# A change to a kernel

A Trainium2 kernel in raw Bass. Each change is traced through the code before it is run; then its result is given, and at the end why.

## The inputs

The reference program's inputs, by name, type and shape:

~~~text
x: float32 [4, 512, 256]
ctx_1024: float32 [4, 1601, 256]
L0_attn_Wq: float32 [256, 1024]
L0_attn_Wk: float32 [256, 1024]
L0_attn_Wv: float32 [256, 1024]
L0_attn_Wo: float32 [1024, 256]
L0_attn_bo: float32 [256]
L0_attn_rel_pos_bias: float32 [16, 256]
L0_xattn_Wq: float32 [256, 256]
L0_xattn_bq: float32 [256]
L0_xattn_Wkv: float32 [512, 256]
L0_xattn_bkv: float32 [512]
L0_xattn_q_gamma: float32 [16]
L0_xattn_k_gamma: float32 [16]
L0_ffn_classifier_weight: float32 [40, 256]
L0_ffn_e_score_correction_bias: float32 [40]
L0_ffn_gate_up_proj: float32 [40, 256, 256]
L0_ffn_down_proj: float32 [32, 256, 128]
~~~

## The kernel

This version passes the check below. Parts that the changes do not touch are left out, as marked.

~~~python
import math
from collections import namedtuple
from contextlib import ExitStack
import concourse.bass as bass
from concourse import mybir
F32 = mybir.dt.float32
F32R = mybir.dt.float32r
I32 = mybir.dt.int32
ALU = mybir.AluOpType
ACT = mybir.ActivationFunctionType
AX = mybir.AxisListType
P = 128
B, T, D = 4, 512, 256
# ... lines 14 to 21 left out
M_KEYS = 1601
# ... lines 23 to 44 left out
def rsqrt(dve, chain, out, x, tmp, done=None):
    chain.then_wait(dve.tensor_scalar(out.bitcast(I32), x.bitcast(I32), -0.5, float(RSQRT_MAGIC),
                                      ALU.mult, ALU.add))
    for step in range(3):
# ... lines 49 to 53 left out
        if step == 2 and done is not None:
# ... lines 55 to 57 left out
def layernorm(dve, chain, out, x, tiles, stats, mean_var, var, rstd, tmp, done=None):
# ... lines 59 to 66 left out
    for t in range(tiles):
        last = dve.tensor_scalar(out[:, t, :], x[:, t, :], mean_var[:, t, 0:1], rstd[:, t:t + 1],
                                 ALU.subtract, ALU.mult)
        if done is not None and t % TT == TT - 1:
            last.then_inc(done, 1)
    return last
def self_attention(nc, held, x, wq, wk, wv, wo, bo, bias_rev, ext_scratch, x1, rows, slots):
    STEPS = PAIRS * TT
    LAG_T = 2
    LAG_PV = 4
    SLOTS = 6
# ... lines 78 to 98 left out
    def fills_of(s):
        b, i = divmod(s, STEPS)
        return [(kind, b + ahead, n) for kind, ahead, n in FILLS.get(i, ()) if 0 <= b + ahead < B]
# ... lines 102 to 110 left out
    with ExitStack() as ctx:
# ... lines 112 to 132 left out
        probs = sb("probs", [P, SLOTS, T])
# ... lines 134 to 206 left out
        def value_step(s):
            pair, at = divmod(s - LAG_PV - (TT - 1), TT)
# ... lines 209 to 261 left out
        def run_gpsimd(pool):
# ... lines 263 to 269 left out
            for s in range(STEPS * B):
                b, i = divmod(s, STEPS)
                for t in (2 * s, 2 * s + 1):
# ... lines 273 to 275 left out
                    pool.tensor_scalar(probs[:, t % SLOTS, 0:w], probs[:, t % SLOTS, 0:w],
# ... lines 277 to 281 left out
        def run_tensor(pe):
            def product(out, parts, chunks):
                n = 0
                for c in range(chunks):
                    (a_hi, a_lo), (b_hi, b_lo) = parts(c)
                    for u, v in ((a_hi, b_hi), (a_hi, b_lo), (a_lo, b_hi)):
                        last = pe.matmul(out, u, v, start=(n == 0), stop=(n == 3 * chunks - 1))
                        n += 1
                return last
            def fill(this):
# ... lines 292 to 300 left out
                elif kind in ("q", "k"):
# ... lines 302 to 308 left out
                elif kind == "v":
# ... lines 310 to 345 left out
            def turn(t):
# ... lines 347 to 350 left out
                for k in range(r + 1):
                    last = pe.transpose(ptr[t % 2][:, k * P:(k + 1) * P],
                                        probs[:, t % SLOTS, k * P:(k + 1) * P], ident[:])
                last.then_inc(pt_psum, 1)
            def times_v(pair):
                b, p = divmod(pair, PAIRS)
                pe.wait_ge(pt_even, TT * (pair + 1))
                pe.wait_ge(pt_odd, TT * (pair + 1))
                if pair >= 1:
                    pe.wait_ge(ot_ready, pair)
                wait_out(pe, fill_at["v", b, TT * (p // 4) + TT - 1])
                for k in range(TT):
                    for a in range(2):
                        h = 2 * p + a
                        last = pe.matmul(po[a * DH:(a + 1) * DH, k * P:T],
                                         v_sb[:, k, h * DH:(h + 1) * DH],
                                         pt[:, pt_at(h, k, k):pt_at(h, k, TT)],
                                         start=(k == 0), stop=(k == TT - 1))
                last.then_inc(o_psum, 1)
            pe.wait_ge(ident_ready, 1)
            for s in range(FIRST, LAST):
# ... lines 372 to 378 left out
                if value_step(s) is not None:
                    times_v(value_step(s))
        def run_scalar(act):
            def high(this):
# ... lines 383 to 390 left out
                elif kind == "v":
# ... lines 392 to 399 left out
            def exps(t):
# ... lines 401 to 403 left out
                act.activation(probs[:, t % SLOTS, 0:w], probs[:, t % SLOTS, 0:w], ACT.Exp,
# ... lines 405 to 426 left out
        def run_vector(dve, first_halves, first_norm):
# ... lines 428 to 448 left out
            def biased(t):
# ... lines 450 to 453 left out
                if t >= SLOTS:
                    dve.wait_ge(pt_psum, t - SLOTS + 1)
                dve.wait_ge(s_psum, t + 3 if r == 0 else t + 1)
                dve.tensor_tensor_reduce(out=probs[:, t % SLOTS, 0:w], in0=scores_at(t),
# ... lines 458 to 467 left out
            def norm_x(batch, n):
# ... lines 469 to 472 left out
                elif n == TT:
# ... lines 474 to 479 left out
                elif n <= TT + 3:
                    newton()
                elif n <= 2 * TT + 3:
# ... lines 483 to 494 left out
            for n, (r, hi, lo) in enumerate(zip(raw, w_hi, w_lo)):
                if n == 1:
                    for this in fills_of(FIRST):
                        low(this)
                dve.wait_ge(w_hi_done, n + 1)
                dve.tensor_tensor(lo[:].rearrange("p c n -> p (c n)"), r,
                                  hi[:].rearrange("p c n -> p (c n)").bitcast(F32),
                                  ALU.subtract).then_inc(w_ready, 1)
            for s in range(FIRST + 1, LAST):
                b, i = divmod(s, STEPS)
                if 0 <= s < STEPS * B:
                    biased(2 * s)
                    biased(2 * s + 1)
                if 0 <= s - LAG_T < STEPS * B:
                    t = 2 * (s - LAG_T)
                    h, r, w = tile_of(t)
                    dve.wait_ge(pt_psum, t + 1)
                    if t // (2 * TT) >= 2:
                        dve.wait_ge(o_psum, t // (2 * TT) - 1)
                    dve.tensor_copy(pt_blocks(h, r), turned(t)).then_inc(pt_even, 1)
                if 0 <= s < STEPS * B:
                    dve.wait_ge(exp_ready, 2 * s + 2)
                    dve.reciprocal(recip[:, 2 * i:2 * i + 2], sums[:, 2 * i:2 * i + 2]
                                   ).then_inc(recip_ready, 1)
                for this in fills_of(s):
                    low(this)
                if value_step(s) is not None:
                    pair = value_step(s)
                    if pair >= OUTS:
                        dve.wait_ge(fill_psum, fill_at["y", (pair - OUTS) // PAIRS, TT - 1] + 1)
                    dve.wait_ge(o_psum, pair + 1)
                    dve.tensor_copy(ot[:, pair % OUTS, :], po[:]).then_inc(ot_ready, 1)
                if s == HALVES_AT:
                    first_halves(dve)
                if s == NORM_AT:
                    first_norm(dve)
                if 0 <= b < B - 1 and 0 <= i - NORM_X_AT < 2 * TT + 4:
                    norm_x(b + 1, i - NORM_X_AT)
        def weights_used(eng):
            eng.wait_ge(fill_psum, fill_at["k", B - 1, PAIRS - 1] + 1)
        def finished(eng):
            eng.wait_ge(fill_psum, len(what))
            eng.wait_ge(fill_out, dve_out[-1])
            eng.wait_ge(x1_out, 16 * B)
            eng.wait_ge(filled, 16 * (STEPS * B + 1 + TOP_K * TILES // 2))
        def psum_left(eng):
            eng.wait_ge(fill_out, dve_out[-1])
        return Programs(run_sync, run_gpsimd, run_tensor, run_scalar, run_vector), weights_used, finished, psum_left
def cross_attention(nc, held, finished, psum_left, x1, ctx_t, wq_t, bq, wkv_t, bkv, q_gamma, k_gamma, x2, cls_t, score_bias, rows,
                    picked, sent):
    SAFE = 40.0
    ROWS = 2 * XD
    QUADS = H // 4
    KT = -(-M_KEYS // P)
    GROUPS = [(0, 4), (4, 8), (8, 12), (12, KT)]
# ... lines 550 to 555 stand in the diff
    SPAN = 402
    SPAN_AT = [0, 400, 800, M_KEYS - SPAN]
    PLAN = [("kv", 0), ("kv", 1), ("kv", 2), ("kv", 3), ("o", 0), ("x", 0), ("x", 1), ("kv", 4),
            ("q", 0), ("q", 1), ("kv", 5), None, ("kv", 6), ("kt", 0), ("kt", 1), ("kv", 7),
            ("kt", 2), ("o", 0), ("kv", 8), ("kt", 3), ("kv", 9), ("kv", 10), ("kv", 11), ("kv", 12),
            ("qt", 0), ("qt", 1), ("qt", 2), ("qt", 3), ("kt", 4), ("kt", 5), ("o", 0), ("kt", 6),
            ("kt", 7), ("kt", 8), ("kt", 9), ("kt", 10), ("kt", 11), ("kt", 12), ("qt", 4), ("qt", 5),
            ("qt", 6), ("qt", 7), None, ("o", 0), None, None, None, None, None, None, None, None]
    RMS_AT = [4, 16, 23, 26]
    NORM_K_AT = [7, 8, 9, 10, 19, 20, 21, 22, 26, 27, 28, 29, 30]
    SPLIT_AFTER = 3
    CUTS = -(-KT // 2)
    CUT_AT = {4: 2, 6: 3, 12: 4, 17: 5, 21: 6}
    CUT_NEXT_AT = {31: 0, 33: 1}
    SQUARE_Q_AT = 10
    RMS_Q_AT = 11
    NORM_Q_AT = 14
    GAIN_Q_AT = 15
    CUT_Q_AT = [16, 29]
    LOAD_AT = {5: 4, 7: 5, 13: 6}
    LOAD_NEXT_AT = {18: 0, 22: 1, 32: 2, 34: 3}
    LOAD_X_AT = 15
    STORE_AT = 6
    NORM_X_AT = 44
    O_AT = 4
    PRO_BANKS = [6, 7, 0, 1, 2, 3, 4, 5]
    ROUTED = B - 1
    ROUTE = {(B - 2, 42): ("rx", 0, 0), (B - 2, 44): ("rx", 0, 1), (B - 2, 45): ("rl", 0, 0),
             (B - 2, 51): ("rk", 0, 0), (B - 1, 6): ("rx", 1, 0), (B - 1, 7): ("rx", 1, 1),
             (B - 1, 10): ("rl", 1, 0), (B - 1, 19): ("rk", 1, 0), (B - 1, 22): ("rx", 2, 0),
             (B - 1, 23): ("rx", 2, 1), (B - 1, 26): ("rl", 2, 0), (B - 1, 32): ("rk", 2, 0)}
    ROUTE_CONSTS_AT = (B - 2, 36)
    ROUTE_LOADS_AT = (B - 2, 30)
    ROUTE_LOAD_AT = {(B - 2, 30): 0, (B - 2, 32): 1, (B - 1, 16): 2}
    ROUTE_NORM_AT = {(B - 2, 38): 0, (B - 1, 1): 1, (B - 1, 17): 2}
    ROUTE_EXP_AT = {(B - 2, 48): 0, (B - 1, 12): 1, (B - 1, 28): 2}
    ROUTE_STORE_AT = {(B - 1, 5): 0, (B - 1, 20): 1, (B - 1, 36): 2}
    SEND_FROM = 2
    SEND_LAG = 3
    SENDS_IN_16 = 24
    WEIGHTS_AT = (B - 1, 21)
    MORE_CONSTS_AT = (B - 2, 44)
    HUGE = 3.0e38
    FAR = 1.0e6
    def rows_of(c):
        return min(P, M_KEYS - c * P)
    def quad(j):
        b, r = divmod(j, SLOTS)
        return b, r // KT, r % KT, rows_of(r % KT)
    def slots_of(b):
        return range(O_AT + 1) if b == B else range(SLOTS)
    def step_of(b, s):
        if (b, s) in ROUTE:
            return ROUTE[b, s]
        step = PLAN[s]
        if step is None or step[0] == "o" and not (b >= 0 and b * SLOTS + s > KT):
            return None
# ... lines 613 to 630 stand in the diff
            if kind in ("kt", "qt") or b < 0 and kind in ("x", "kv"):
                n_act += 1
            else:
                n_dve += 1
# ... lines 635 to 640 stand in the diff
        def sb(name, shape, dt=F32):
            return ctx.enter_context(nc.sbuf_tensor("xa_" + name, shape, dt))
        def sem(name):
            return held.enter_context(nc.semaphore("xa_" + name))
        maxima = sb("maxima", [P, H, TT, 2])
        wkv_hi = sb("wkv_hi", [P, KD, 2 * D], F32R)
        wkv_lo = sb("wkv_lo", [P, KD, 2 * D], F32R)
        x_sb = sb("x", [P, TT, D])
        raw = [sb(f"raw{i}", [P, KD, 2 * P]) for i in range(2)]
        ct_hi = [sb(f"ct_hi{i}", [P, KD, 2 * P], F32R) for i in range(2)]
        ct_lo = [sb(f"ct_lo{i}", [P, KD, 2 * P], F32R) for i in range(2)]
        xn = sb("xn", [P, TT, D])
        wq_sb = sb("wq", [P, KD, D])
        bq_row = sb("bq", [P, D])
        bkv_row = sb("bkv", [P, 2 * D])
        gammas = sb("gammas", [P, 2, XD])
        gain = sb("gain", [P, XD])
        bound = sb("bound", [P, 1])
        unsafe = sb("unsafe", [P, 1], I32)
        ident = sb("ident", [P, P])
        ones = sb("ones", [P, P], F32R)
        stats = sb("stats", [P, TT, 6])
        mean_var = sb("mean_var", [P, TT, 2])
        var = sb("var", [P, TT])
        rstd = sb("rstd", [P, TT])
        tmp = sb("tmp", [P, TT])
        xt = sb("xt", [P, KD, T])
        place_i = sb("place_i", [P, ROUTED * TT, TOP_K], I32)
        k_area = sb("k_area", [P, 14, D])
        qb = sb("qb", [P, 2, TT, D // 2])
        q_lo = sb("q_lo", [P, TT, D], F32R)
        k_aug, v_one = [None, None], [None, None]
        v_one[0] = sb("v_one0", [P, KT, H, XD + 1])
        k_tok = [sb(f"k_tok{i}", [P, H, ROWS], F32R) for i in range(TURNED)]
        kb = [k_area[:, 0:4, :], k_area[:, 4:8, :], k_area[:, 8:9, :]]
        sq = k_area[:, 9:14, :]
        k_aug[0] = sb("k_aug0", [P, QUADS, M_KEYS + 1], F32R)
        k_aug[1] = sb("k_aug1", [P, QUADS, M_KEYS + 1], F32R)
        q_aug = [sb(f"q_aug{i}", [P, Q_RING, T], F32R) for i in range(2)]
        v_one[1] = sb("v_one1", [P, KT, H, XD + 1])
        probs = sb("probs", [P, RING, 2, T])
        q_shift = sb("q_shift", [P, QUADS, T], F32R)
        o_sb = sb("o", [P, T])
        o_norm = sb("o_norm", [P, TT, 4, XD])
        rec = sb("rec", [P, TT, 4])
        square_sum = [sb(f"square_sum{i}", [P, 4 * H]) for i in range(2)]
        rms = [sb(f"rms{i}", [P, 4 * H]) for i in range(4)]
        rms_q = sb("rms_q", [P, TT * H])
        rms_tmp = [sb(f"rms_tmp{i}", [P, 4 * H]) for i in range(2)]
        q_hi = xt[:].rearrange("p c t -> p (c t)").rearrange("p (t d) -> p t d", t=TT).bitcast(F32R)
        q_heads = qb[:].rearrange("p a t (h d) -> p (a t h) d", d=XD)
        packed_area = k_area[:].rearrange("p n d -> p (n d)")[:, 0:ROUTED * TT * ROW]
        packed = packed_area.rearrange("p (t w) -> p t w", w=ROW)
        meta = packed[:, :, D:].rearrange("p t (a k) -> p t a k", k=TOP_K)
        xr = [xn[:], qb[:].rearrange("p a t d -> p (a t d)").rearrange("p (t d) -> p t d", t=TT), xn[:]]
# ... lines 696 to 718 left out
        banks = ctx.enter_context(nc.psum_tensor("xa_banks", [P, 8, 512], F32))
# ... lines 720 to 753 left out
        pv_done = sem("pv_done")
        o_ready = sem("o_ready")
# ... lines 756 to 770 left out
        def sq_at(c):
            return 4 if c == KT - 1 else c % 4
# ... lines 773 to 798 left out
        def run_sync(sp, first_weights):
# ... lines 800 to 803 left out
            for b in range(-1, B + 1):
                nb = b + 1
                for s in slots_of(b):
# ... lines 807 to 823 left out
                    if (b, s) in ROUTE_LOAD_AT:
# ... lines 825 to 828 left out
                        elif r == 1:
# ... lines 830 to 833 left out
                    if (b, s) == WEIGHTS_AT:
                        sp.wait_ge(pv_done, (B - 1) * SLOTS)
# ... lines 836 to 840 left out
        def run_gpsimd(pool, more_consts):
            chain = Chain(pool, pool_chain)
            def cut(batch, g):
# ... lines 844 to 846 left out
                pool.wait_ge(prep_psum, fill_of(before_b, "kv", min(2 * before_g + 1, KT - 1)) + 1)
# ... lines 848 to 851 left out
            def square_k(batch, c):
                m, g, i = rows_of(c), c // 4, c % 4
                pool.wait_ge(k_out, batch * KT + c + 1)
                if i == 0 and c < KT - 1 and batch * 4 + g >= 1:
# ... lines 856 to 858 left out
            def norm_k(batch, c):
# ... lines 860 to 864 left out
                pool.wait_ge(kn_ready, batch * KT + c + 1)
            def split_k(batch, c):
                m, g, i = rows_of(c), c // 4, c % 4
                slot = (batch * KT + c) % TURNED
                if c >= TURNED:
                    pool.wait_ge(prep_psum, fill_of(batch, "kt", c - TURNED) + 1)
                elif batch >= 1:
                    pool.wait_ge(prep_psum, fill_of(batch - 1, "kt", KT + c - TURNED) + 1)
# ... lines 873 to 898 left out
            def route_consts():
                pool.wait_ge(prep_psum, fill_of(B - 1, "kt", KT - 1) + 1)
# ... lines 901 to 932 left out
            for b in range(-1, B + 1):
                nb = b + 1
                for s in slots_of(b):
                    step = step_of(b, s)
                    if step is not None and step[0] == "o":
                        g = (b * SLOTS + s) // KT - 1
                        if g == QUADS * B - 1:
                            continue
# ... lines 941 to 955 left out
                    if b == B - 1 and s >= SEND_FROM:
                        pool.wait_ge(pv_done, b * SLOTS + s - SEND_LAG + 1)
# ... lines 958 to 960 left out
                    if nb >= B:
                        continue
                    if nb >= 1 and step is not None and step[0] == "kv":
# ... lines 964 to 968 left out
                    if nb == 0:
                        continue
                    if s + SPLIT_AFTER < SLOTS and (PLAN[s + SPLIT_AFTER] or ("", 0))[0] == "kt":
# ... lines 972 to 983 left out
        def run_tensor(pe):
# ... lines 985 to 994 left out
            def turn_k(batch, c, bank):
                m = rows_of(c)
                pe.wait_ge(k_tok_ready, batch * KT + c + 1)
                for g in range(QUADS):
                    last = pe.transpose(banks[:, bank, g * P:g * P + m],
                                        k_tok[(batch * KT + c) % TURNED][0:m, 4 * g:4 * g + 4, :]
# ... lines 1001 to 1004 left out
                pe.wait_ge(xn_ready, batch + 1)
                for t in range(TT):
                    last = pe.transpose(banks[:, bank, t * P:(t + 1) * P],
                                        xn[:, t, c * P:(c + 1) * P], ident[:])
                return last
            def project_q(batch, half, bank):
                wait_out(pe, fill_of(batch, "x", 1))
                if batch == 0:
                    pe.wait_ge(w_in, 80)
                for i in range(2):
                    t = 2 * half + i
                    for c in range(KD):
                        last = pe.matmul(banks[:, bank, i * D:(i + 1) * D],
                                         xt[:, c, t * P:(t + 1) * P], wq_sb[:, c, :],
                                         start=(c == 0), stop=(c == KD - 1))
                return last
            def turn_q(batch, n, bank):
                half, g, part = n // 4, n // 2 % 2, (q_hi, q_lo)[n % 2]
                pe.wait_ge(q_tok_ready, 2 * batch + half + 1)
                for t in range(TT):
                    last = pe.transpose(banks[:, bank, t * P:(t + 1) * P],
                                        part[:, t, g * P:(g + 1) * P].bitcast(F32), ident[:])
                return last
            def turn_heads(group, bank):
                for t in range(TT):
                    last = pe.transpose(banks[:, bank, t * P:(t + 1) * P],
                                        o_sb[:, t * P:(t + 1) * P], ident[:])
                return last
            def turn_row(r, c, bank):
                pe.wait_ge(xr_ready, r + 1)
                for t in range(TT):
                    last = pe.transpose(banks[:, bank, t * P:(t + 1) * P],
                                        packed[:, TT * r + t, c * P:(c + 1) * P], ident[:])
                return last
            def classify(r, bank):
                wait_out(pe, fill_at[next(at for at, step in ROUTE.items() if step == ("rx", r, 1))])
                pe.wait_ge(router_in, 32)
                for t in range(TT):
                    for c in range(KD):
                        last = pe.matmul(banks[:, bank, t * E_ALL:(t + 1) * E_ALL],
                                         xt[:, c, t * P:(t + 1) * P], cls[:, c, :],
                                         start=(c == 0), stop=(c == KD - 1))
                return last
            def rank(r, bank):
                pe.wait_ge(mask_ready, r + 1)
                pe.wait_ge(route_const, 1)
                pe.matmul(banks[:, bank, 0:TT * E_ALL], earlier_r, mask.rearrange("p t e -> p (t e)"),
                          start=True, stop=False)
                return pe.matmul(banks[:, bank, 0:TT * E_ALL], ones_r, counted[r % 2][:, 0:TT * E_ALL],
                                 start=False, stop=True)
            def prepare(b, s):
                step = step_of(b, s)
                if step is None:
                    return
                kind, i = step[0:2]
# ... lines 1060 to 1068 stand in the diff
                    last = turn_k(b + 1, i, bank_at[f])
                elif kind == "x":
                    last = turn_x(b + 1, i, bank_at[f])
                elif kind == "q":
                    last = project_q(b + 1, i, bank_at[f])
                elif kind == "qt":
                    last = turn_q(b + 1, i, bank_at[f])
                elif kind == "rx":
                    last = turn_row(i, step[2], bank_at[f])
                elif kind == "rl":
                    last = classify(i, bank_at[f])
                elif kind == "rk":
                    last = rank(i, bank_at[f])
                else:
                    last = turn_heads((b * SLOTS + s) // KT - 1, bank_at[f])
                last.then_inc(prep_psum, 1)
            def scores(j, shifted):
                b, g, c, m = quad(j)
                n = 2 * j
                if n >= 2:
                    pe.wait_ge(probs_ready, n - 1)
                parts = [q_aug[0][:, (4 * b + g) % Q_RING, :], q_aug[1][:, (4 * b + g) % Q_RING, :]]
                if shifted:
                    parts.append(q_shift[:, g, :])
                for k, q in enumerate(parts):
                    for i in range(4):
                        rows = slice(ROWS * i, ROWS * (i + 1))
                        keys = (ones[rows, 0:m] if k == 2
                                else k_aug[b % 2][rows, g, c * P:c * P + m])
                        last = pe.matmul(banks[0:m, 2 * ((n + i // 2) % 3) + i % 2, :], keys, q[rows, :],
                                         start=(k == 0), stop=(k == len(parts) - 1))
                        if i % 2 == 1 and k == len(parts) - 1:
                            last.then_inc(s_psum, 1)
            def times_v(j):
                b, g, c, m = quad(j)
                group = j // KT
                pe.wait_ge(probs_ready, 2 * j + 2)
                if c == 0:
                    if group >= 2:
                        pe.wait_ge(o_ready, group - 1)
                    if left_by[group] is not None:
                        wait_out(pe, left_by[group])
                for i in range(4):
                    last = pe.matmul(banks[32 * i:32 * i + XD + 1, 6 + group % 2, :],
                                     v_one[b % 2][0:m, c, 4 * g + i, :],
                                     probs[0:m, (2 * j + i // 2) % RING, i % 2, :],
                                     start=(c == 0), stop=(c == KT - 1))
                last.then_inc(pv_done, 1)
            def largest(b):
                if b >= 1:
                    pe.wait_ge(probs_ready, 2 * SLOTS * b)
                for n in range(2 * H * TT):
                    h, t, half = n // (2 * TT), n // 2 % TT, n % 2
                    count = 2 * H * TT * b + n
                    if count >= 2:
                        pe.wait_ge(max_ready, count - 1)
                    rows = slice(ROWS * (h % 4), ROWS * (h % 4 + 1))
                    for i in range(2):
                        at = SPAN_AT[2 * half + i]
                        for k in range(2):
                            last = pe.matmul(banks[:, 2 * (n % 2) + i, 0:SPAN],
                                             q_aug[k][rows, (4 * b + h // 4) % Q_RING, t * P:(t + 1) * P],
                                             k_aug[b % 2][rows, h // 4, at:at + SPAN],
                                             start=(k == 0), stop=(k == 1))
                    last.then_inc(max_psum, 1)
                for t in range(TT):
                    pe.wait_ge(shift_tok_ready, TT * b + t + 1)
                    if TT * b + t >= 2:
                        pe.wait_ge(shift_ready, TT * b + t - 1)
                    for g in range(QUADS):
                        last = pe.transpose(banks[:, 4 + t % 2, g * P:(g + 1) * P],
                                            k_tok[t % 2][:, 4 * g:4 * g + 4, :]
                                            .bitcast(F32).rearrange("p h d -> p (h d)"), ident[:])
                    last.then_inc(shift_psum, 1)
                pe.wait_ge(shift_ready, TT * (b + 1))
            def run(b, shifted):
                for s in slots_of(b):
# ... lines 1146 to 1154 stand in the diff
            run(-1, False)
            pe.wait_ge(const_ready, 3)
            pe.wait_ge(gain_done, 1)
            risk = pe.value_load(unsafe[0:1, 0:1], min_val=0, max_val=1)
            with pe.If(risk > 0):
                for b in range(B):
                    wait_out(pe, prepared[b])
                    largest(b)
                    run(b, True)
            with pe.Else():
                for b in range(B):
                    wait_out(pe, prepared[b])
                    run(b, False)
            run(B, False)
        def run_scalar(act):
            act.wait_ge(wkv_in, 16)
            act.activation(wkv_hi[:], wkv_raw, ACT.Copy).then_inc(wkv_hi_done, 1)
            for g in range(2):
                act.wait_ge(ctx_in[g], 16)
                act.activation(ct_hi[g][:], raw[g][:], ACT.Copy).then_inc(ct0_hi_done, 1)
            finished(act)
            def evacuate(b, s):
                step = step_of(b, s)
                if step is None or not (step[0] in ("kt", "qt") or b < 0 and step[0] in ("x", "kv")):
                    return
                kind, i = step[0:2]
                nb, f = b + 1, fill_at[b, s]
                act.wait_ge(prep_psum, f + 1)
                if kind == "kv":
                    m = rows_of(i)
                    act.wait_ge(k_out, i + 1)
                    act.activation(v_one[0][0:m, i, :, 0:XD],
                                   banks[0:m, bank_at[f], D:2 * D].rearrange("p (h d) -> p h d", h=H), ACT.Copy
                                   ).then_inc(prep_out_act, 1)
                    return
                if kind == "kt":
                    m = rows_of(i)
                    act.activation(k_aug[nb % 2][:, :, i * P:i * P + m],
                                   banks[:, bank_at[f], :].rearrange("p (g k) -> p g k", g=QUADS)
                                   [:, :, 0:m], ACT.Copy).then_inc(prep_out_act, 1)
                elif kind == "x":
                    act.activation(xt[:, i, :], banks[:, bank_at[f], :], ACT.Copy
                                   ).then_inc(prep_out_act, 1)
                else:
                    act.activation(q_aug[i % 2][:, (4 * nb + i // 2) % Q_RING, :],
                                   banks[:, bank_at[f], :], ACT.Copy).then_inc(prep_out_act, 1)
            def high_first(s):
                step = step_of(-1, s)
                if step is not None and step[0] == "kv":
                    c = step[1]
                    m, g, i = rows_of(c), c // 4, c % 4
                    act.wait_ge(k_out, c + 1)
                    if i == 0 and 1 <= g < 3:
                        act.wait_ge(rms_ready, g)
                    act.activation(sq[0:m, sq_at(c), :], kb[KB_OF[g]][0:m, i, :], ACT.Square
                                   ).then_inc(sq_ready, 1)
                if s + SPLIT_AFTER < SLOTS and (PLAN[s + SPLIT_AFTER] or ("", 0))[0] == "kt":
# ... lines 1212 to 1239 left out
            for b in range(-1, B):
                for s in slots_of(b):
                    if b < 0 and step_of(b, s) is not None and step_of(b, s)[0] == "kv":
# ... lines 1243 to 1245 left out
                    for n in range(2 * (b * SLOTS + s), 2 * (b * SLOTS + s) + 2) if b >= 0 else ():
                        _, _, _, m = quad(n // 2)
                        act.wait_ge(s_psum, n + 1)
                        if n >= RING:
                            act.wait_ge(pv_done, (n - RING) // 2 + 1)
# ... lines 1251 to 1253 left out
                    if not (b < 0 and step_of(b, s) is not None and step_of(b, s)[0] == "kv"):
# ... lines 1255 to 1278 left out
        def run_vector(dve):
            chain = Chain(dve, dve_chain)
            def newton(out, x, tmp, done=None):
# ... lines 1282 to 1286 left out
                if done is not None:
# ... lines 1288 to 1290 left out
            def rms_part(part, squares, total, out, tmp, done):
                if part == 0:
# ... lines 1293 to 1295 left out
                elif part == 1:
# ... lines 1297 to 1302 left out
            def rms_k(batch, g, part):
                lo, hi = GROUPS[g]
                m, n = rows_of(lo), (hi - lo) * H
                if part == 0:
                    dve.wait_ge(sq_ready, batch * KT + hi)
                if part == 1 and batch >= 1:
                    dve.wait_ge(k_tok_ready, (batch - 1) * KT + hi)
                rms_part(part, sq[0:m, sq_at(lo):sq_at(lo) + hi - lo, :].rearrange("p t (h d) -> p (t h) d", h=H),
# ... lines 1311 to 1383 left out
            def evacuate(b, s):
                step = step_of(b, s)
                if step is None or step[0] in ("kt", "qt") or b < 0 and step[0] == "x":
# ... lines 1387 to 1391 left out
                    dve.wait_ge(prep_psum, f + 1)
                    dve.tensor_copy(xt[:, step[2], :], banks[:, bank, :]).then_inc(prep_out, 1)
                    return
                if kind == "rl":
                    dve.wait_ge(prep_psum, f + 1)
                    pick(i, banks[:, bank, 0:TT * E_ALL].rearrange("p (t e) -> p t e", e=E_ALL))
                    return
                if kind == "rk":
                    dve.wait_ge(prep_psum, f + 1)
                    pack(i, f, banks[:, bank, 0:TT * E_ALL].rearrange("p (t e) -> p t e", e=E_ALL))
                    return
                if kind == "kv":
                    m, g = rows_of(i), i // 4
                    if i % 4 == 0 and g == 2:
                        dve.wait_ge(k_tok_ready, nb * KT + GROUPS[0][1])
                    elif i % 4 == 0 and nb >= 1:
                        dve.wait_ge(k_tok_ready, (nb - 1) * KT + GROUPS[g + 2 if g == 0 else g][1])
                    dve.wait_ge(prep_psum, f + 1)
                    dve.tensor_tensor(kb[KB_OF[g]][0:m, i % 4, :], banks[0:m, bank, 0:D],
                                      bkv_row[0:m, 0:D], ALU.add).then_inc(k_out, 1)
                    if nb == 0:
                        return
                    dve.tensor_copy(v_one[nb % 2][0:m, i, :, 0:XD],
                                    banks[0:m, bank, D:2 * D].rearrange("p (h d) -> p h d", h=H)
                                    ).then_inc(prep_out, 1)
                    return
                dve.wait_ge(prep_psum, f + 1)
                if kind == "kt":
                    m = rows_of(i)
                    dve.tensor_copy(k_aug[nb % 2][:, :, i * P:i * P + m],
                                    banks[:, bank, :].rearrange("p (g k) -> p g k", g=QUADS)
                                    [:, :, 0:m]).then_inc(prep_out, 1)
                elif kind == "x":
                    dve.tensor_copy(xt[:, i, :], banks[:, bank, :]).then_inc(prep_out, 1)
                elif kind == "q":
                    dve.tensor_tensor(qb[:, :, 2 * i:2 * i + 2, :],
                                      banks[:, bank, :].rearrange("p (t a d) -> p a t d", t=2, a=2),
                                      bq_row[:].rearrange("p (a d) -> p a d", a=2).unsqueeze(2)
                                      .to_broadcast([P, 2, 2, D // 2]), ALU.add
                                      ).then_inc(prep_out, 1)
                elif kind == "qt":
                    dve.tensor_copy(q_aug[i % 2][:, (4 * nb + i // 2) % Q_RING, :], banks[:, bank, :]
                                    ).then_inc(prep_out, 1)
                else:
                    group = (b * SLOTS + s) // KT - 1
                    heads = banks[:, bank, :].rearrange("p (t j d) -> p t j d", t=TT, j=4)
                    chain.then_wait(dve.reciprocal(rec[:], heads[:, :, :, XD:XD + 1]
                                                   .rearrange("p t j d -> p t (j d)")))
                    if group >= 1:
                        dve.wait_ge(x2_part, group)
                    dve.tensor_tensor(o_norm[:], heads[:, :, :, 0:XD],
                                      rec[:].unsqueeze(3).to_broadcast([P, TT, 4, XD]), ALU.mult
                                      ).then_inc(prep_out, 1)
                    if group == QUADS * B - 1:
                        wait_out(dve, f)
# ... lines 1447 to 1452 stand in the diff
                          ).then_inc(xn_ready, 1)
            def shift(b):
                for n in range(2 * H * TT):
                    h, t, half = n // (2 * TT), n // 2 % TT, n % 2
                    dve.wait_ge(max_psum, 2 * H * TT * b + n + 1)
                    dve.tensor_reduce(maxima[:, h, t, half:half + 1],
                                      banks[:, 2 * (n % 2):2 * (n % 2) + 2, 0:SPAN],
                                      AX.XY, ALU.max).then_inc(max_ready, 1)
                dve.wait_ge(max_ready, 2 * H * TT * (b + 1))
                for t in range(TT):
                    dve.memset(k_tok[t % 2][:].bitcast(F32), 0.0).then_inc(shift_zeroed, 1)
                    dve.wait_ge(shift_zeroed, TT * b + t + 1)
                    dve.tensor_reduce(k_tok[t % 2][:, :, 0:1], maxima[:, :, t, :], AX.X, ALU.max,
                                      negate=True).then_inc(shift_tok_ready, 1)
                    dve.wait_ge(shift_psum, TT * b + t + 1)
                    dve.tensor_copy(q_shift[:, :, t * P:(t + 1) * P],
                                    banks[:, 4 + t % 2, :].rearrange("p (g k) -> p g k", g=QUADS)
                                    ).then_inc(shift_ready, 1)
            def low_first(s):
                if s + SPLIT_AFTER < SLOTS and (PLAN[s + SPLIT_AFTER] or ("", 0))[0] == "kt":
                    c = PLAN[s + SPLIT_AFTER][1]
                    m, g, i = rows_of(c), c // 4, c % 4
                    dve.wait_ge(k0_hi_done, c + 1)
                    dve.tensor_tensor(k_tok[c % TURNED][0:m, :, XD:ROWS],
                                      kb[KB_OF[g]][0:m, i, :].rearrange("p (h d) -> p h d", h=H),
                                      k_tok[c % TURNED][0:m, :, 0:XD].bitcast(F32), ALU.subtract
                                      ).then_inc(k_tok_ready, 1)
                if s in CUT_AT:
                    g = CUT_AT[s]
                    n = cut_size(g)
                    dve.wait_ge(ct0_hi_done, g + 1)
                    dve.tensor_tensor(ct_lo[g % 2][:, :, 0:n], raw[g % 2][:, :, 0:n],
                                      ct_hi[g % 2][:, :, 0:n].bitcast(F32), ALU.subtract
                                      ).then_inc(ct_ready, 1)
                if s in CUT_Q_AT:
                    half, n = CUT_Q_AT.index(s), TT * H // 2
                    dve.wait_ge(q0_hi_done, half + 1)
                    hi, lo = (q.rearrange("p t (h a d) -> p (t h) a d", a=2, d=XD)
                              for q in (q_hi, q_lo[:]))
                    dve.tensor_tensor(lo, q_heads[:, half * n:(half + 1) * n, :].unsqueeze(2)
                                      .to_broadcast([P, n, 2, XD]), hi.bitcast(F32), ALU.subtract
                                      ).then_inc(q_tok_ready, 1)
            dve.wait_ge(gain_done, 1)
            risk = dve.value_load(unsafe[0:1, 0:1], min_val=0, max_val=1)
            for b in range(-1, B + 1):
                nb = b + 1
                if 0 <= b < B:
                    with dve.If(risk > 0):
                        shift(b)
# ... lines 1502 to 1516 stand in the diff
                        choose(ROUTE_EXP_AT[b, s])
                    if nb >= B:
                        continue
                    for g, at in enumerate(RMS_AT):
                        if 0 <= s - at < 3:
                            rms_k(nb, g, s - at)
                    if 0 <= s - RMS_Q_AT < 3:
                        if s == RMS_Q_AT:
                            dve.wait_ge(q_sq_ready, nb + 1)
                        rms_part(s - RMS_Q_AT, xn[:].rearrange("p t (h d) -> p (t h) d", h=H),
                                 square_sum[1][:], rms_q[:], rms_tmp[1][:], None)
                    if s == NORM_Q_AT:
                        chain.then_wait(dve.tensor_tensor(
                            q_heads, q_heads, rms_q[:].unsqueeze(2).to_broadcast([P, TT * H, XD]),
                            ALU.mult))
                    if s == GAIN_Q_AT:
                        dve.tensor_tensor(q_heads, q_heads, gain[:].unsqueeze(1)
                                          .to_broadcast([P, TT * H, XD]), ALU.mult
                                          ).then_inc(q_ready, 1)
                    if s == NORM_X_AT and nb + 1 < B:
                        normalise_x(nb + 1)
        def through(eng):
            eng.wait_ge(x2_part, QUADS * B)
        def stored(eng):
            eng.wait_ge(xr_out, 16 * ROUTED)
        def sent_ready(eng):
            eng.wait_ge(row_ready, ROUTED)
        return (Programs(run_sync, run_gpsimd, run_tensor, run_scalar, run_vector), first_loads, first_halves,
                first_norm, Kept(x_sb, cls, bias_row, router_in, through, stored, sent_ready))
def experts(nc, held, kept, sent, x2, gate_up_p, down_p, rows, slots, picked, out):
    SENTINELS = 2
    LAST = B - 1
    HUGE = 3.0e38
    FAR = 1.0e6
    TO_TILES = 1.5 * 2 ** 23 * P
    ZEROS = 16
    X_RING = 6
    T_RING = 3
    H_RING = 3
    W_RING = 3
    Y_RING = 16
    SCATTERS = 8
    SUMMED = [n // 3 for n in range(7 * 3)] + [7, 7, 8]
    EARLY = 40
    AHEAD = 2
    SENT_BEFORE = LAST * TT * TOP_K
    ALONE = 12
    TOKENS_AT = {48: 0, 56: 1, 64: 2}
    FIRST_WEIGHTS = 22
    EARLY_STEPS = 24
    SKIPS = {"x": 4096, "to_send": 4608 + 288 + 14 * D * 4 - TILES * D * 4}
    CHUNK = 2
    with ExitStack() as ctx:
        def sb(name, shape, dt=F32):
            return ctx.enter_context(nc.sbuf_tensor("mo_" + name, shape, dt))
        def skip(name, n=None):
            sb("skip_" + name, [P, (SKIPS[name] if n is None else n) // 4])
# ... lines 1574 to 1647 left out
        banks = ctx.enter_context(nc.psum_tensor("mo_banks", [P, 8, 512], F32))
# ... lines 1649 to 2186 left out
~~~

## The check

Each version is built for the chip and then run in the instruction-level simulator with its race detector on. The run must end, and the outputs must be finite and agree with the reference within bounds. A version can fail by a data race, a semaphore race, a deadlock, NaN or inf, wrong values, a read of memory that it has not written, or a refusal by the build. The simulator fills memory that was never written with NaN and refuses most reads of bytes that still belong to an earlier tile.

## Change 1, to the kernel above

~~~diff
--- before.py
+++ after.py
@@ -550,6 +550,7 @@
     KB_OF = [0, 1, 0, 2]
     SLOTS = QUADS * KT
     LAG_PV = 2
+    PAIRED = 42
     RING = 6
     TURNED = 3
     Q_RING = 6
@@ -613,18 +614,32 @@
         if step[0] != "o" and b + 1 >= B:
             return None
         return step
+    def values_of(b, s):
+        j = b * SLOTS + s
+        if b < 0:
+            return []
+        if b < B - 1 and s < PAIRED:
+            chunks = [j - 2, j - 1] if s % 2 == 0 else []
+        else:
+            chunks = [j - LAG_PV]
+        return [v for v in chunks if 0 <= v < B * SLOTS]
+    def values_first(b, s):
+        return not (0 <= b < B - 1 and s < PAIRED) or any(v % KT == 0 for v in values_of(b, s))
     fill_at, bank_at, left_by, holder = {}, {}, {}, {}
+    group_at = {}
     act_out, dve_out, prepared, before = {}, {}, {}, {}
     n_act = n_dve = 0
-    for b in range(-1, B + 1):
-        for s in slots_of(b):
-            group = (b * SLOTS + s - LAG_PV) // KT
-            if group >= 0 and (b * SLOTS + s - LAG_PV) % KT == 0:
-                left_by[group] = holder.get(6 + group % 2)
-            if step_of(b, s) is None:
-                continue
+    group = -1
+    for b, s, part in ((b, s, part) for b in range(-1, B + 1) for s in slots_of(b) for part in range(2)):
+        if (part == 0) == values_first(b, s):
+            for v in values_of(b, s):
+                if v % KT == 0:
+                    group = v // KT
+                    left_by[group] = holder.get(6 + group % 2)
+        elif step_of(b, s) is not None:
             kind = step_of(b, s)[0]
             f = len(fill_at)
+            group_at[f] = group
             bank = PRO_BANKS[f % 8] if b < 0 else 7 - group % 2
             fill_at[b, s], bank_at[f], before[f] = f, bank, holder.get(bank)
             holder[bank] = f
@@ -635,6 +650,8 @@
             act_out[f], dve_out[f] = n_act, n_dve
             if kind in ("kv", "kt", "x", "q", "qt"):
                 prepared[b + 1] = f
+    def copies_o(b, s):
+        return [v // KT for v in values_of(b, s) if v % KT == KT - 1]
     def fill_of(batch, kind, i):
         return fill_at[batch - 1, PLAN.index((kind, i))]
     with ExitStack() as ctx:
@@ -1060,9 +1077,9 @@
                 f = fill_at[b, s]
                 if before[f] is not None:
                     wait_out(pe, before[f])
-                group = (b * SLOTS + s - LAG_PV) // KT
-                if group >= 1:
-                    pe.wait_ge(o_ready, group)
+                copied = (b * SLOTS + s) // KT if kind == "o" else group_at[f]
+                if copied >= 1:
+                    pe.wait_ge(o_ready, copied)
                 if kind == "kv":
                     last = keys_values(b + 1, i, bank_at[f])
                 elif kind == "kt":
@@ -1146,9 +1163,12 @@
                     j = b * SLOTS + s
                     if 0 <= b < B:
                         scores(j, shifted)
-                    if 0 <= j - LAG_PV < B * SLOTS:
-                        times_v(j - LAG_PV)
-                    prepare(b, s)
+                    if not values_first(b, s):
+                        prepare(b, s)
+                    for v in values_of(b, s):
+                        times_v(v)
+                    if values_first(b, s):
+                        prepare(b, s)
             psum_left(pe)
             pe.wait_ge(const_ready, 2)
             pe.wait_ge(wkv_ready, 1)
@@ -1447,6 +1467,10 @@
                         cols = x_sb[:, :, (QUADS - 1) * 4 * XD:]
                         dve.tensor_tensor(cols, cols, o_norm[:].rearrange("p t j d -> p t (j d)"), ALU.add
                                           ).then_inc(x2_part, 1)
+            def copy_groups(b, s):
+                for group in copies_o(b, s):
+                    dve.wait_ge(pv_done, (group + 1) * KT)
+                    dve.tensor_copy(o_sb[:], banks[:, 6 + group % 2, :]).then_inc(o_ready, 1)
             def normalise_x(batch):
                 dve.wait_ge(x_norm_in, 16 * (batch + 1))
                 layernorm(dve, chain, xn, xn, TT, stats, mean_var, var[:], rstd[:], tmp[:]
@@ -1502,15 +1526,14 @@
                     with dve.Else():
                         dve.nop()
                 for s in slots_of(b):
+                    crossing = len(values_of(b, s)) == 2 and values_first(b, s)
+                    if crossing:
+                        copy_groups(b, s)
                     evacuate(b, s)
                     if b < 0:
                         low_first(s)
-                    j = b * SLOTS + s - LAG_PV
-                    if j >= 0 and j % KT == KT - 1:
-                        group = j // KT
-                        dve.wait_ge(pv_done, j + 1)
-                        dve.tensor_copy(o_sb[:], banks[:, 6 + group % 2, :]
-                                        ).then_inc(o_ready, 1)
+                    if not crossing:
+                        copy_groups(b, s)
                     if (b, s) in ROUTE_NORM_AT:
                         normalise_row(ROUTE_NORM_AT[b, s])
                     if (b, s) in ROUTE_EXP_AT:
~~~

### Trace

1. The hunks in order:
   - `PAIRED = 42` is added.
   - `values_of`, `values_first` and `group_at` are added. The planning loop is rewritten over (b, s, part), setting `left_by`, `bank_at`, `before` and `holder`.
   - `copies_o` is added.
   - `prepare` waits `o_ready` for `copied` instead of a lag-based group.
   - `run` in `run_tensor` issues `times_v` from `values_of`, before or after `prepare`.
   - `copy_groups` is added (banks 6/7 to `o_sb`, waits `pv_done`, increments `o_ready`).
   - The DVE slot loop calls it before or after `evacuate`. No buffer is added.

2. Constants. KT = ceil(1601/128) = 13. QUADS = 4, H = 16 and SLOTS = `QUADS * KT` = 52; PLAN holds 52 entries. The "o" entries stand at 4, 17, 30 and 43.

3. Is every chunk issued once and in order?
   - b = 0: s=0 gives -2, -1, filtered to none; s=1 none; s=2 gives [0,1]; s=40 gives [38,39]; s=41 none; s=42 gives [40]; s=51 gives [49].
   - b=1, s=0 gives [50,51]; s=2 gives [52,53].
   - At b=2, s=51 the chunk is 153; b=3 uses the single form, so s=0 gives [154]. b=4 gives 206 and 207.

   All 208 chunks appear, ascending, so `pv_done` still equals chunk number plus one.

4. Can scores, exps and values block each other? At even slot j, `scores(j)` waits `probs_ready` 2j-1, and `times_v(j-1)` waits 2j, the exps of slot j-1. Those exps wait `pv_done` at `(n - RING) // 2 + 1`, which is j-3 for slot j-1: chunks through j-4, issued at slot j-2. For an odd slot j, exps need chunk j-3, issued at slot j-1 with j-2; that pair needs only exps of slot j-2. The three score bank pairs are reused under unchanged waits. Ring 6 holds tiles 2j-4 to 2j+1, so no circular wait arises.

5. Does the plan agree with PE order? When `values_first` is false, part 0 does the fill and part 1 the values; when true, the reverse. `run` does exactly the same with `prepare` and `times_v`. For b = -1 `values_of` is empty. Fill numbers stay in slot order, so `act_out` and `dve_out` keep their order.

6. Bank ownership, b=0:
   - s=0,1: group is -1, bank `7 - group % 2` = 6. s=2 is values first (0 % 13 == 0): `left_by[0]` = holder of bank 6, the fill of s=1, waited by `times_v(0)`; the s=2 fill then takes bank 7.
   - s=14, [12,13], values first: chunk 13 opens group 1 in bank 7 after `wait_out(pe, left_by[1])`, the fill of slot 13 (kt0, evacuated by ACT). The slot 14 fill takes bank 6 and waits `o_ready` 1.
   - s=26, [24,25]: 26 does not begin here, so the fill goes first, in bank 6 with group 1 in bank 7. s=27 fills bank 6 again. s=28 opens group 2 in bank 6 after the s=27 fill has left; its own fill takes bank 7 after `o_ready` 2.
   - s=40, [38,39]: group 3 opens in bank 7, and the fill goes to bank 6 after `o_ready` 3.
   - b=1: s=0 and s=1 fill bank 6; s=2 opens group 4 there.

   Each fill sits in a bank whose earlier group has been copied, and each group opens after the last fill leaves. The Trainium skill's PSUM page says engines must be kept apart by bank and quadrant; these waits do so.

7. Does the crossing slot deadlock on DVE? At s=14 PE does chunk 12, chunk 13, then `prepare`, which waits `o_ready` 1. DVE has `crossing` true (two values, values first), so `copy_groups` precedes `evacuate(14)`, and waits `pv_done` 13, signalled by chunk 12. Had evacuation of a DVE fill come first, it would wait on a fill that waits on that copy; the order used avoids that. Chunk 13 waits only on exps of slot 13 and fills of slots up to 13, with DVE past slot 13. Slot 40 has the same form with `pv_done` 39. The exact lines where ACT places its evacuation are left out; either side of the exps of slot 13 closes, since those need chunk 10 at most.

8. The non-crossing ends. At s=26 PE prepares qt2, then does 24 and 25; DVE copies group 1 at `pv_done` 26. qt2 needs `q_tok_ready` half 0, already needed by qt0 at s=24. At b=1, s=0 DVE evacuates kv0 before copying group 3, and PE issues kv0 before [50,51]: consistent. At b=3 copies follow evacuation and values precede fills, with one chunk per slot. There the closing chunk's slot fills the bank of the group before it; the opening chunk falls one slot later, after the DVE copy.

9. Is `o_sb` overwritten while PE reads it? Group 0 is copied at 14 and turned at 17; group 1 at 26 and 30; group 2 at 40 and 43; group 3 at next s=0 and 4. DVE's own evacuation of the "o" fill waits `prep_psum` before the next copy, so the transposes are complete. For "o", `copied` is 17//13 = 1, 30//13 = 2, 43//13 = 3, 56//13 = 4, each covering the group turned. At b=4, s=4 `copied` is 212//13 = 16, while `group_at` stays 15, giving bank 6; group 14's copy is long counted, and `before` covers earlier fills. This closes too.

10. Does moving kv0 before chunks 50 and 51 race on `v_one`? The kv0 evacuation of batch b+1 writes chunk column 0 of the buffer batch b-1 used. Chunks 50 and 51 read columns 11 and 12; column 0's last reader was chunk 39, issued many slots earlier on PE. The TensorE page states that matmuls complete in program order, so `prep_psum` covers it.

11. Other readers. `q_aug` and `k_aug` depend on `scores`, still ahead of `prepare`. Pool's `pv_done` waits are in b=3, where pacing is unchanged; `pv_done` 156 for the weights is still reached. `pv_done` has one incrementing engine, as has `o_ready`. The new copy has the removed one's operands, so it is legal. The left-out lines with other waits cannot be checked.

12. Weighing. No fault follows from the printed lines. The riskiest access is the fill into bank 6 at slot 14 right after group 0 ends; `pe.wait_ge(o_ready, copied)` with the DVE copy ahead of `evacuate` closes it. The forecast is that the version passes.

Verdict before the run: it passes the check (chance of passing: 86 in 100).

### Result

The version passed the check. It also gave the right result on a Trainium2 chip.

## Why change 1 passed

A near version failed with a data race:

~~~text
RaceCondition: Single-core race (core 0)
WRITE(xa_o) without proper synchronization with prior op READ(xa_o) which is PE instruction #5723, but this WRITE is only synchronized with PE instructions through #5722.
Prior Instruction I-20707 :  PE Matmult wait:S[xa_o_ready]>=15 out=[dt.float32@xa_banks_set+3072:[[4096, 128], [1, 128]]] in=[dt.float32@xa_ident_set:[[128, 128], [1, 128]], dt.float32@xa_o_set:[[512, 128], [1, 128]]] start_tensor_calc=True stop_tensor_calc=True is_transpose=True tile_size=(128, 128) tile_position=(0, 0) 
[cut]
~~~

From that version to this one:

~~~diff
--- before.py
+++ after.py
@@ -1078,6 +1078,7 @@
                 if before[f] is not None:
                     wait_out(pe, before[f])
-                if group_at[f] >= 1:
-                    pe.wait_ge(o_ready, group_at[f])
+                copied = (b * SLOTS + s) // KT if kind == "o" else group_at[f]
+                if copied >= 1:
+                    pe.wait_ge(o_ready, copied)
                 if kind == "kv":
                     last = keys_values(b + 1, i, bank_at[f])
~~~

The easiest place to break is the last "o" fill, at b = 4, s = 4. It turns group 15 out of `o_sb`, so the sixteenth copy must be done. The planning loop opens no group after 15, so `group_at` stays 15 there. The line `copied = (b * SLOTS + s) // KT if kind == "o" else group_at[f]` gives 212 // 13 = 16, and `pe.wait_ge(o_ready, copied)` then covers that copy.

The near version waits on `group_at[f]`. Its message shows a PE transpose that reads `xa_o` under `wait:S[xa_o_ready]>=15`, with output at 3072, which is bank 6, the bank of that fill. The unsynchronised write to `xa_o` is, likely, the group 15 copy. That copy waits `pv_done` 208, which covers PE only through the last `times_v`. The next PE work is this transpose, which fits #5722 against #5723.

The other "o" fills were safe under `group_at`, since each follows the opening of the next group. The old code had (212 - 2) // 13 = 16. The rule comes from code and message: a reader of `o_sb` needs the count of the copy that it turns.

The trace in hindsight. Step 9 decided it: it recounts `copied` as 16 against a `group_at` of 15. Step 12 ranks the slot 14 fill as riskiest, but the near run broke at the last "o" fill.

Step 8, "the opening chunk falls one slot later, after the DVE copy", is false for PE: group 13's first chunk, 169, waits `o_ready` 12, while group 12's copy makes it 13. The banks differ, so nothing breaks. The same step's words about the fill in the closing chunk's slot are empty: at b = 3 those slots, 1, 14, 27 and 40, hold no fill.

Step 7's deadlock question is idle: slots 14 and 40 hold kt1 and qt6, for which DVE's `evacuate` returns at once.

Steps 7 and 11 leave ACT's order and other waits to left-out lines; the pass settles those doubts for the simulator, and the chip run gave the right result.

To carry over. When a semaphore count is taken from a planner's current group instead of slot arithmetic, recount it for the last group, where no later group opens to raise the number. A reader of a shared buffer must be ordered after the copy it reads, here by that copy's count.
